# A change to a kernel

A Trainium2 kernel in raw Bass. Each change is traced through the code before it is run; then its result is given, and at the end why.

## The inputs

From the reference program:

~~~python
kernel_name = 'mk_adj_ffn_d1_adj_256_90e4c5'
~~~

The reference program's inputs, by name, type and shape:

~~~text
x: float32 [4096, 256]
adj: float32 [4096, 4096]
L0_gnn_W: float32 [256, 256]
L0_gnn_a: float32 [512]
L0_ffn_Wr: float32 [256, 8]
L0_ffn_br: float32 [8]
L0_ffn_ln_g: float32 [8, 256]
L0_ffn_ln_b: float32 [8, 256]
L0_ffn_W1: float32 [8, 256, 1024]
L0_ffn_b1: float32 [8, 1024]
L0_ffn_W2: float32 [8, 1024, 256]
L0_ffn_b2: float32 [8, 256]
~~~

## The kernel

This version passes the check below. Parts that the changes do not touch are left out, as marked.

~~~python
from contextlib import ExitStack
import concourse.bass as bass
from concourse import mybir
ALU = mybir.AluOpType
ACT = mybir.ActivationFunctionType
F32 = mybir.dt.float32
F16 = mybir.dt.float16
BF16 = mybir.dt.bfloat16
U32 = mybir.dt.uint32
I32 = mybir.dt.int32
P = 128
SLOPE = 0.2
LN_EPS = 1e-5
MASKED = 1.0e15
LOSCALE = 1024.0
PSCALE = 1024.0
def build(nc, x, adj, gnn_w, gnn_a, w_r, b_r, ln_g, ln_b, w1, b1, w2, b2, out):
    N, D = x.shape
    E = w_r.shape[1]
    HID = w1.shape[2]
    T = N // P
    KD = D // P
    HC = HID // P
    G = 4
    GJ = T // G
    GW = GJ * P
    HALF = N // 2
    S = 2
    R = S * P
    REGION = N + R
# ... lines 31 to 36 stand in the diff
    wsplit_dram = nc.dram_tensor("wsplit_dram", [E * CHUNKS, P, 2 * CW], F16, kind="Internal").ap()
    y_dram = nc.dram_tensor("y_dram", [2 * N + FT * R, D], F32, kind="Internal").ap()
    adj_tiles = adj.rearrange("(t p) n -> t p n", p=P)
    x_view = x.rearrange("(t p) d -> p t d", p=P)
    out_view = out.rearrange("(t p) d -> p t d", p=P)
    w1_view = w1.rearrange("e (k p) h -> e k p h", p=P)
    w2_view = w2.rearrange("e (q c p) d -> e q p c d", q=2, p=P)
    y_view = y_dram[0:2 * N, :].rearrange("(t p k) d -> p t (k d)", p=P, k=2)
    with ExitStack() as ctx:
        def sb(name, shape, dt, stack=ctx):
            return stack.enter_context(nc.sbuf_tensor(name, shape, dt))
        def sem(name):
            return ctx.enter_context(nc.semaphore(name))
        def row_like(buffer, start, width):
            return buffer[:, start:start + width]
        tp = [ctx.enter_context(nc.psum_tensor(f"tp{u}", [P, GW], F32)) for u in range(2)]
        acc = [ctx.enter_context(nc.psum_tensor(f"acc{u}", [P, 2 * D], F32)) for u in range(2)]
        xt_ps = ctx.enter_context(nc.psum_tensor("xt_ps", [P, 512], F32))
        rt_ps = ctx.enter_context(nc.psum_tensor("rt_ps", [P, 512], F32))
        x_all = sb("x_all", [P, T, D], F32)
        ident = sb("ident", [P, P], F32)
        top_all = sb("top_all", [P, T, 2], F32)
        gate = sb("gate", [P, 2, T], F32)
        count = sb("count", [P, E], F32)
        table_e = sb("table_e", [1, FT], I32)
        table_row = sb("table_row", [1, FT], I32)
        tail_row = sb("tail_row", [1, E], I32)
        g_cols = sb("g_cols", [P, E, KD], F32)
        b_cols = sb("b_cols", [P, E, KD], F32)
        b1_cols = sb("b1_cols", [P, E, HC], F32)
        front = ExitStack()
        adj_sb = sb("adj_sb", [P, N], F32, front)
        bias_sb = sb("bias_sb", [P, N], BF16, front)
# ... lines 70 to 72 left out
        wh = sb("wh", [P, T, 2, D], F16, front)
# ... lines 74 to 81 left out
        w_r_sb = sb("w_r_sb", [P, KD, E], F32, front)
        b_r_rep = sb("b_r_rep", [P, E], F32, front)
        s_col8 = sb("s_col8", [P, T], F32, front)
        half_neg = sb("half_neg", [P, T], F32, front)
        big = sb("big", [P, 1], F32, front)
# ... lines 87 to 112 left out
        wcat = row_like(sc[1], 0, KD * (D + 2)).rearrange("p (k n) -> p k n", k=KD)
        a_rep = row_like(sc[1], 1024, 2 * D).rearrange("p (k n) -> p k n", k=2)
        wa_rep = row_like(sc[1], 1536, KD * P).rearrange("p (k n) -> p k n", k=KD)
        bst = row_like(sc[1], 2048, T * 6).rearrange("p (t n) -> p t n", t=T)
        mean, var, rstd, s_col, gap = (row_like(sc[1], 2560 + T * k, T) for k in range(5))
        wjunk = row_like(sc[1], 3072, D)
        zrow = sb("zrow", [P, S * ROW], F32, front)
        tb = sb("tb", [1, 3 * E * FT], F32, front)
        iota_t = sb("iota_t", [1, FT], F32, front)
        small = sb("small", [P, 5 * E], F32, front)
        front.close()
        ffn_stack = ExitStack()
# ... lines 125 to 131 stand in the diff
        x_down = sb("x_down", [P, KD * R], F16, ffn_stack)
        hf = sb("hf", [P, HC * R], F32, ffn_stack)
        h_hi = [sb(f"h_hi{u}", [P, HC * R], F16, ffn_stack) for u in range(2)]
        h_lo = [sb(f"h_lo{u}", [P, HC * R], F16, ffn_stack) for u in range(2)]
        y_sb = sb("y_sb", [P, S, D], F32, ffn_stack)
        dump = sb("dump", [P, S], F32, ffn_stack)
# ... lines 138 to 144 stand in the diff
        s_wp = sem("w_chunk_rest_done")
        s_ve1 = sem("ln1_var_eps_done")
        s_ve2 = sem("ln2_var_eps_done")
# ... lines 148 to 154 stand in the diff
        s_apart = sem("carries_a_register_wait")
        s_st = sem("ln_stats_done")
        s_var = sem("ln_var_done")
        s_rstd = sem("rstd_done")
# ... lines 159 to 161 left out
        s_wa = sem("wa_done")
# ... lines 163 to 167 left out
        s_adj = [sem(f"adj_half_loaded{h}") for h in range(2)]
        s_mk = [sem(f"mask_half_done{h}") for h in range(2)]
# ... lines 170 to 173 left out
        s_b = [sem(f"masked_half_done{h}") for h in range(2)]
# ... lines 175 to 202 left out
        s_tail = sem("tails_zeroed")
        s_d = sem("gate_gap_done")
        s_ge = sem("gate_exp_done")
# ... lines 206 to 212 stand in the diff
        s_xh = sem("ffn_x_split")
        s_g1 = sem("ffn_hidden_half_in_psum")
        s_ge1 = sem("ffn_gelu_half_done")
        s_hc = sem("ffn_h_hi_done")
        s_hh = sem("ffn_hidden_split")
        s_g2 = sem("ffn_y_in_psum")
        s_yc = sem("ffn_y_low_added")
# ... lines 220 to 226 stand in the diff
        block = ctx.enter_context(nc.Block())
        def chain(eng, sem_, base):
            n = [0]
            def link(ins):
                n[0] += 1
                ins.then_inc(sem_, 1)
                eng.wait_ge(sem_, base + n[0])
            return link, n
        def apart(eng):
            eng.sem_inc(s_apart, 1)
# ... lines 237 to 263 stand in the diff
                src = w1_view[e, q] if q < 2 else w2_view[e, q - 2]
                dst = wf[q % 2][:, :]
                if q >= 2:
                    dst = dst.rearrange("p (c d) -> p c d", d=D)
                sp.dma_start(dst, src).then_inc(s_wf[q % 2], 16)
            def store_w(e, q):
                sp.wait_ge(s_wsp, CHUNKS * e + q + 1)
                sp.dma_start(wsplit_dram[CHUNKS * e + q], wsp[q % 2][:, :]).then_inc(s_wst[q % 2], 16)
# ... lines 272 to 280 stand in the diff
                    for h in range(2):
                        if not (last and q == CHUNKS - 1):
                            sp.wait_ge(s_mk[h], i + 1)
                            load_adj(i + 1, h)
                    if not (first and q < 2):
                        sp.wait_ge(s_wsp, i - 1)
# ... lines 287 to 292 left out
            with sp.Fori(1, E - 1) as e:
                tile_step(e)
            tile_step(E - 1, last=True)
            store_w(E - 1, CHUNKS - 1)
            for u in range(2):
                sp.wait_ge(s_wst[u], 16 * E * CHUNKS // 2)
            def load_expert(e):
                sp.dma_start(w_sb[:, e * CHUNKS * 2 * CW:(e + 1) * CHUNKS * 2 * CW].rearrange("p (q n) -> p q n", q=CHUNKS),
                             wsplit_dram[e * CHUNKS:(e + 1) * CHUNKS].rearrange("q p n -> p q n")).then_inc(s_wl[e], 16)
            for h in range(2):
                sp.wait_ge(s_mk[h], T)
            load_expert(0)
            sp.wait_ge(s_m, T)
            sp.wait_ge(s_c, T)
            sp.wait_ge(s_relu, T)
# ... lines 308 to 315 stand in the diff
            for u in range(2):
                sp.wait_ge(s_sc[u], 32 * TO)
            sp.wait_ge(s_av, G * T)
            sp.wait_ge(s_slot, T)
# ... lines 320 to 348 stand in the diff
            pool.memset(tri[:, :], 1.0).then_inc(s_ps, 1)
            pool.memset(half_neg[:, :], -0.5).then_inc(s_ps, 1)
            pool.memset(ones[:, :], 1.0).then_inc(s_ps, 1)
            pool.memset(zrow[:, :], 0.0).then_inc(s_ps, 1)
            pool.wait_ge(s_ps, 5)
            pool.affine_select(out=ident[:, :], in_=ident[:, :], compare_op=ALU.not_equal, fill=1.0, base=0,
                               pattern=[[-1, P]], channel_multiplier=1).then_inc(s_pc, 1)
            pool.affine_select(out=tri[:, :], in_=tri[:, :], compare_op=ALU.is_gt, fill=0.0, base=0,
                               pattern=[[1, P]], channel_multiplier=-1).then_inc(s_pc, 1)
            pool.affine_select(out=off_diag[:, :], in_=ones[:, :], compare_op=ALU.not_equal, fill=0.0, base=0,
                               pattern=[[-1, P]], channel_multiplier=1).then_inc(s_pc, 1)
            pool.iota(iota_e[:, :], [[1, E]], base=0, channel_multiplier=0,
                      allow_small_or_imprecise_dtypes=True).then_inc(s_pc, 1)
            pool.iota(count[:, :], [[REGION, E]], base=0, channel_multiplier=0,
                      allow_small_or_imprecise_dtypes=True).then_inc(s_pc, 1)
            pool.iota(iota_t[:, :], [[1, FT]], base=0, channel_multiplier=0,
# ... lines 365 to 374 stand in the diff
            def cast_w(e, q):
                if not (isinstance(e, int) and e == 0 and q < 2):
                    pool.wait_ge(s_wst[q % 2], 16 * (2 * e + q // 2))
                    apart(pool)
                src = w1_view[e, q] if q < 2 else w2_view[e, q - 2]
                dst = wsp[q % 2][:, 0:CW]
                if q >= 2:
                    dst = dst.rearrange("p (c d) -> p c d", d=D)
                pool.dma_start(dst, src).then_inc(s_wc[q % 2], 16)
            def split_w(e, q):
# ... lines 385 to 388 left out
                pool.tensor_tensor(wf[u][:, :], wf[u][:, :], wsp[u][:, 0:CW], ALU.subtract).then_inc(s_wp, 1)
                pool.wait_ge(s_wp, i + 1)
                apart(pool)
                pool.tensor_scalar(wsp[u][:, CW:2 * CW], wf[u][:, :], LOSCALE, 0.0, ALU.mult, ALU.add).then_inc(s_wsp, 1)
            def rstd1(n):
                pool.wait_ge(s_mv1, n + 1)
                apart(pool)
                pool.tensor_scalar(rs1[:, 0:1], mv1[:, 1:2], 1.0, LN_EPS, ALU.mult, ALU.add).then_inc(s_ve1, 1)
                pool.wait_ge(s_ve1, n + 1)
                pool.tensor_tensor(rs1[:, 1:2], rs1[:, 0:1], half_neg[:, 0:1], ALU.pow).then_inc(s_r1, 1)
            def rstd2(n):
                pool.wait_ge(s_mv2, n + 1)
                apart(pool)
                pool.tensor_scalar(rs2[:, 0:1], mv2[:, 1:2], 1.0, LN_EPS, ALU.mult, ALU.add).then_inc(s_ve2, 1)
                pool.wait_ge(s_ve2, n + 1)
                pool.tensor_tensor(rs2[:, 1:2], rs2[:, 0:1], half_neg[:, 0:1], ALU.pow).then_inc(s_r2, 1)
            def copy_row(n, u):
# ... lines 406 to 408 left out
                pool.tensor_copy(row_a[u][:, D:ROW], dest[:, bass.ds(n, 1), 0]).then_inc(s_rows, 1)
                pool.tensor_copy(row_b[u][:, D:ROW], dest[:, bass.ds(n, 1), 1]).then_inc(s_rows, 1)
            def scatter_rows(n, u):
# ... lines 412 to 414 left out
                for k, rows in enumerate((row_a, row_b)):
                    pool.indirect_dma_start(
                        out=rows_dram[:, :], out_offset=bass.IndirectOffsetOnAxis(ap=slot[u][:, k:k + 1], axis=0),
                        in_=rows[u][:, :], in_offset=None).then_inc(s_sc[u], 16)
# ... lines 419 to 439 left out
            with pool.Fori(1, E - 1) as e:
# ... lines 441 to 444 left out
            for u in range(2):
                pool.wait_ge(s_sc[u], 32 * TO)
            pool.wait_ge(s_av, G * T)
# ... lines 448 to 461 stand in the diff
                if within(t, 2, FT):
# ... lines 463 to 469 stand in the diff
                apart(pool)
                for s in range(S):
                    pool.indirect_dma_start(
# ... lines 473 to 486 stand in the diff
        def _(pe):
            pe.wait_ge(s_pc, 7)
            def project_t(i, u):
# ... lines 490 to 492 left out
                for k in range(KD):
                    m = pe.transpose(tp[u][:, k * P:(k + 1) * P], xn[u][:, k * P:(k + 1) * P], ident[:, :])
                m.then_inc(s_xnt_ps, 1)
            def project(i, u):
# ... lines 497 to 500 left out
                for k in range(KD):
                    pe.matmul(tp[u][:, 512:512 + D + 2], xnt[u][:, k * P:(k + 1) * P], wcat[:, k, :],
                              start=(k == 0), stop=(k == KD - 1))
                for k in range(KD):
                    m = pe.matmul(acc[u][:, 0:P], wa_rep[:, k, :], xnt[u][:, k * P:(k + 1) * P],
                                  start=(k == 0), stop=(k == KD - 1))
                m.then_inc(s_wh, 1)
            pe.wait_ge(s_wa, 1)
            def first_step(i, u):
# ... lines 510 to 513 left out
            steps(pe, first_step)
            def p_transpose(i, u, g):
# ... lines 516 to 519 left out
                for c in range(GJ):
                    m = pe.transpose(tp[g % 2][:, c * P:(c + 1) * P], sc[u][:, (GJ * g + c) * P:(GJ * g + c + 1) * P], ident[:, :])
# ... lines 522 to 533 left out
            def router_t(i):
                pe.wait_ge(s_xl, i + 1)
                for k in range(KD):
                    m = pe.transpose(xt_ps[:, k * P:(k + 1) * P], xn[0][:, k * P:(k + 1) * P], ident[:, :])
                m.then_inc(s_xlp, 1)
            def router_mm(i):
# ... lines 540 to 542 left out
                for k in range(KD):
                    m = pe.matmul(rt_ps[:, 0:E], xnt[0][:, k * P:(k + 1) * P], w_r_sb[:, k, :], start=(k == 0), stop=(k == KD - 1))
# ... lines 545 to 549 left out
            def attend(i, u):
# ... lines 551 to 565 left out
                if within(i, 2, T + 1):
                    router_pos(i - 2)
                if within(i, 1, T):
# ... lines 569 to 581 stand in the diff
            def up(t):
                e = expert_of(t)
                pe.wait_ge(s_wr, e + 1)
                pe.wait_ge(s_xh, t + 1)
                for c in range(HC):
                    if c % (HC // 2) == 0 and within(t, 1, FT):
                        pe.wait_ge(s_ge1, 2 * t - 1 + c // (HC // 2))
                    o = tp[c // 4][:, (c % 4) * R:(c % 4 + 1) * R]
                    for k in range(KD):
                        at = e * (CHUNKS * 2 * CW) + k * 2 * CW + c * P
                        w_hi = w_sb[:, bass.ds(at, P)]
                        w_lo = w_sb[:, bass.ds(at + CW, P)]
                        cols = slice(k * R, (k + 1) * R)
                        pe.matmul(o, w_hi, x_hi[:, cols], start=(k == 0), stop=False)
                        pe.matmul(o, w_hi, x_lo[:, cols], start=False, stop=False)
                        m = pe.matmul(o, w_lo, x_down[:, cols], start=False, stop=(k == KD - 1))
                    if c % (HC // 2) == HC // 2 - 1:
                        m.then_inc(s_g1, 1)
            def down(t, u):
                e = expert_of(t)
                pe.wait_ge(s_hh, t + 1)
                if within(t, 1, FT):
                    pe.wait_ge(s_y, t)
                for c in range(HC):
                    w_both = w_blocks[:, bass.ds(e * CHUNKS + 2 + c // 4, 1), :, (c % 4) * D:(c % 4 + 1) * D].rearrange("p a z n -> p (a z) n")
                    w_hi = w_both[:, 0, :]
                    for s in range(S):
                        pe.matmul(acc[s][:, :], h_hi[u][:, c * R + s * P:c * R + (s + 1) * P], w_both,
                                  start=(c == 0), stop=False, skip_group_check=True)
                    for s in range(S):
                        m = pe.matmul(acc[s][:, 0:D], h_lo[u][:, c * R + s * P:c * R + (s + 1) * P], w_hi,
                                      start=False, stop=(c == HC - 1), skip_group_check=True)
                m.then_inc(s_g2, 1)
# ... lines 615 to 641 stand in the diff
                    if within(i, 2, T):
                        act.wait_ge(s_wh, i - 1)
                    act.activation(xnt[u][:, :], tp[u][:, 0:D], ACT.Copy).then_inc(s_xnt, 1)
                if within(i, 1, T):
                    n, v = i - 1, 1 - u
                    act.wait_ge(s_wh, n + 1)
# ... lines 648 to 660 stand in the diff
                act.activation(sc[u][:, 0:HALF], t_row[:, 0:HALF], ACT.Relu, bias=s_col8[:, bass.ds(n, 1)],
                               scale=1.0 - SLOPE).then_inc(s_relu, 1)
            def exps(n, u, h):
                if h == 0:
                    act.wait_ge(s_m, n + 1)
                cols = slice(h * HALF, (h + 1) * HALF)
                act.activation(sc[u][:, cols], sc[u][:, cols], ACT.Exp, bias=neg_m[u][:, 0:1], scale=1.0,
                               accum_out=rsum[u][:, h:h + 1]).then_inc(s_e[h], 1)
            def p_hi(i, g):
# ... lines 670 to 672 left out
                act.activation(pt_hi[g][:, :], tp[g % 2][:, :], ACT.Copy, scale=PSCALE).then_inc(s_hi, 1)
            def router(n):
                act.wait_ge(s_xlp, n + 1)
                act.activation(xnt[0][:, :], xt_ps[:, 0:D], ACT.Copy).then_inc(s_xlt, 1)
            def attend(i, u):
# ... lines 678 to 682 left out
                if within(i, 0, T - 3):
                    mask(i + 2, 0)
# ... lines 685 to 692 left out
                if within(i, 0, T - 3):
                    mask(i + 2, 1)
                if now:
                    p_hi(i, 3)
                if within(i, 0, T - 2):
                    exps(i + 1, 1 - u, 1)
# ... lines 699 to 719 stand in the diff
                e = expert_of(t)
                act.wait_ge(s_xtp, t + 1)
                if within(t, 1, FT):
                    act.wait_ge(s_xh, t)
                for k in range(KD):
                    ins = act.activation(xg[:, k * R:(k + 1) * R], xt_ps[:, k * R:(k + 1) * R], ACT.Identity,
                                         bias=b_cols[:, bass.ds(e, 1), k], scale=g_cols[:, bass.ds(e, 1), k])
                ins.then_inc(s_xg, 1)
            def gelu(t):
                e = expert_of(t)
                for c in range(HC):
                    if c % (HC // 2) == 0:
                        act.wait_ge(s_g1, 2 * t + 1 + c // (HC // 2))
                        if c == 0 and within(t, 1, FT):
                            act.wait_ge(s_hh, t)
                    ins = act.activation(hf[:, c * R:(c + 1) * R], tp[c // 4][:, (c % 4) * R:(c % 4 + 1) * R], ACT.Gelu,
                                         bias=b1_cols[:, bass.ds(e, 1), c])
                    if c % (HC // 2) == HC // 2 - 1:
                        ins.then_inc(s_ge1, 1)
            act.wait_ge(s_tab, 1)
            for u in range(2):
# ... lines 741 to 778 stand in the diff
                    link(dve.tensor_tensor_reduce(wjunk, wcat[:, k, 0:D], a_rep[:, h, :], 1.0, 0.0,
# ... lines 780 to 808 stand in the diff
                if within(n, 2, T):
                    dve.wait_ge(s_t, G * (n - 1))
                dve.scalar_tensor_tensor(out=sc[u][:, HALF:N], in0=t_row[:, HALF:N], scalar=s_col8[:, bass.ds(n, 1)],
                                         in1=t2_row[:, HALF:N], op0=ALU.add, op1=ALU.max).then_inc(s_c, 1)
            def masked(n, u, h):
                if h == 0:
                    for k in range(2):
                        dve.wait_ge(s_mk[k], n + 1)
                    diag = bias_sb[:, bass.ds(n * P, P)]
                    dve.tensor_tensor(diag, diag, off_diag[:, :], ALU.mult).then_inc(s_dg, 1)
# ... lines 819 to 822 left out
                cols = slice(h * HALF, (h + 1) * HALF)
                dve.tensor_tensor_reduce(sc[u][:, cols], sc[u][:, cols], bias_sb[:, cols], 1.0, -3.0e38,
                                         ALU.subtract, ALU.max, mx[:, h:h + 1]).then_inc(s_b[h], 1)
                if h == 1:
                    for k in range(2):
                        dve.wait_ge(s_b[k], n + 1)
                    dve.tensor_scalar(neg_m[u][:, :], mx[:, 0:1], mx[:, 1:2], -1.0, ALU.max, ALU.mult).then_inc(s_m, 1)
            def p_lo(i, g):
                dve.wait_ge(s_hi, G * i + g + 1)
                dve.scalar_tensor_tensor(out=pt_lo[g][:, :], in0=tp[g % 2][:, :], scalar=PSCALE, in1=pt_hi[g][:, :],
                                         op0=ALU.mult, op1=ALU.subtract).then_inc(s_lo, 1)
            LINKS = {1: 5, 2: 1, 4: 5, 5: 2}
            def post(i, u, stage):
                link, n = chain(dve, s_post[stage], i * LINKS.get(stage, 0))
                xi = tile_of(i)
                if stage == 1:
                    dve.wait_ge(s_av, G * i + G)
                    dve.wait_ge(s_e[1], i + 1)
                    link(dve.tensor_scalar(rinv[:, 0:1], rsum[u][:, 0:1], rsum[u][:, 1:2], PSCALE, ALU.add, ALU.mult))
                    link(dve.reciprocal(rinv[:, 1:2], rinv[:, 0:1]))
                    link(dve.scalar_tensor_tensor(out=xi, in0=acc[u][:, 0:D], scalar=rinv[:, 1:2], in1=xi, op0=ALU.mult, op1=ALU.add))
                    link(dve.scalar_tensor_tensor(out=xi, in0=acc[u][:, D:2 * D], scalar=rinv[:, 1:2], in1=xi, op0=ALU.mult,
                                                  op1=ALU.add))
# ... lines 846 to 851 left out
                if stage == 2:
# ... lines 853 to 855 left out
                    dve.tensor_scalar(xn[0][:, :], xi, mv1[:, 0:1], rs1[:, 1:2], ALU.subtract, ALU.mult).then_inc(s_xl, 1)
# ... lines 857 to 861 left out
                if stage == 3:
# ... lines 863 to 866 left out
                    dve.tensor_scalar(row_a[u][:, 0:D], xn[0][:, :], mv2[:, 0:1], rs2[:, 1:2], ALU.subtract,
                                      ALU.mult).then_inc(s_row, 1)
                if stage == 4:
# ... lines 870 to 875 left out
                    dve.tensor_copy(top_all[:, bass.ds(i, 1), :].rearrange("p a d -> p (a d)"), top8[:, 0:2]).then_inc(s_top, 1)
# ... lines 877 to 879 left out
                    dve.tensor_tensor(oh[:, :], oh1[:, :], oh2[:, :], ALU.add).then_inc(s_oh, 1)
# ... lines 881 to 921 left out
            dve.tensor_copy(tail_row[0:1, :], count[0:1, :]).then_inc(s_tail_in, 1)
# ... lines 923 to 936 left out
            ex, row, past = (tb[:, (2 * E + k) * FT:(2 * E + k + 1) * FT] for k in range(3))
# ... lines 938 to 945 left out
            dve.tensor_copy(table_row[0:1, :], row).then_inc(s_tab, 1)
            dve.wait_ge(s_top, T)
            dve.tensor_tensor(gate[:, 0, :], top_all[:, :, 1], top_all[:, :, 0], ALU.subtract).then_inc(s_d, 1)
# ... lines 949 to 952 left out
            for u in range(2):
                dve.wait_ge(s_sc[u], 32 * TO)
            def split_x(t):
                dve.wait_ge(s_xg, t + 1)
# ... lines 957 to 959 left out
                dve.tensor_scalar(x_down[:, :], xg[:, :], 1.0 / LOSCALE, None, ALU.mult).then_inc(s_xc, 1)
                dve.wait_ge(s_xc, 2 * t + 2)
                dve.tensor_tensor(x_lo[:, :], xg[:, :], x_hi[:, :], ALU.subtract).then_inc(s_xh, 1)
            def split_h(t, u):
# ... lines 964 to 968 left out
                dve.tensor_tensor(h_lo[u][:, :], hf[:, :], h_hi[u][:, :], ALU.subtract).then_inc(s_hh, 1)
            def result(t):
                e = dve.value_load(table_e[0:1, bass.ds(t, 1)], min_val=0, max_val=E - 1)
                dve.wait_ge(s_g2, t + 1)
                if within(t, 1, FT):
                    dve.wait_ge(s_ysc, 16 * S * t)
                for s in range(S):
                    dve.scalar_tensor_tensor(out=y_sb[:, s, :], in0=acc[s][:, D:2 * D], scalar=1.0 / LOSCALE,
                                             in1=b2_rep[:, bass.ds(e * D, D)], op0=ALU.mult, op1=ALU.add).then_inc(s_yc, 1)
                dve.wait_ge(s_yc, S * t + S)
                for s in range(S):
                    ins = dve.tensor_tensor(y_sb[:, s, :], acc[s][:, 0:D], y_sb[:, s, :], ALU.add)
                ins.then_inc(s_y, 1)
# ... lines 982 to 985 left out
            def pair(t):
                split_x(t + 1)
                result(t - 1)
                split_h(t, 1)
                split_x(t + 2)
                result(t)
                split_h(t + 1, 0)
            pair(1)
            with dve.Fori(1, FT // 2 - 1) as o:
                pair(2 * o + 1)
            split_x(FT - 1)
            result(FT - 3)
            split_h(FT - 2, 1)
# ... lines 999 to 1020 stand in the diff
    import numpy as _np
    import concourse.bacc as _bacc
    from concourse import mybir as _mybir
# ... lines 1024 to 1035 left out
~~~

## The check

Each version is built for the chip and then run in the instruction-level simulator with its race detector on. The run must end, and the outputs must be finite and agree with the reference within bounds. A version can fail by a data race, a semaphore race, a deadlock, NaN or inf, wrong values, a read of memory that it has not written, or a refusal by the build. The simulator fills memory that was never written with NaN and refuses most reads of bytes that still belong to an earlier tile.

## Change 1, to the kernel above

~~~diff
--- before.py
+++ after.py
@@ -31,6 +31,10 @@
     ROW = D + 1
     CHUNKS = 4
     CW = KD * HID // 2
+    XC = 4
+    TC = T // XC
+    YC = 8
+    YT = T // YC
     FT = 2 * N // R + E - 1
     assert D == 256 and HID == 1024 and E == 8 and CW == 1024 and T % 4 == 0 and FT % 2 == 1
     rows_dram = nc.dram_tensor("rows_dram", [E * REGION, ROW], F32, kind="Internal").ap()
@@ -125,7 +129,7 @@
         w_sb = sb("w_sb", [P, E * CHUNKS * 2 * CW], F16, ffn_stack)
         w_blocks = w_sb[:, :].rearrange("p (b z n) -> p b z n", z=2, n=CW)
         b2_rep = sb("b2_rep", [P, E * D], F32, ffn_stack)
-        xs = sb("xs", [P, S, ROW], F32, ffn_stack)
+        xs = [sb(f"xs{u}", [P, S, ROW], F32, ffn_stack) for u in range(2)]
         xg = sb("xg", [P, KD * R], F32, ffn_stack)
         x_hi = sb("x_hi", [P, KD * R], F16, ffn_stack)
         x_lo = sb("x_lo", [P, KD * R], F16, ffn_stack)
@@ -138,7 +142,7 @@
         dz = sb("dz", [P, S], F32, ffn_stack)
         yidx = [sb(f"yidx{u}", [P, S], U32, ffn_stack) for u in range(2)]
         ffn_stack.close()
-        yb = [sb(f"yb{u}", [P, 2, 2 * D], F32) for u in range(2)]
+        y_all = sb("y_all", [P, T, 2 * D], F32)
         s_sx = sem("s_col_copied")
         s_top = sem("top_logits_kept")
         s_te = sem("table_of_experts_done")
@@ -148,7 +152,8 @@
         s_du = sem("dump_rows_done")
         s_dz = sem("dump_choice_done")
         s_x = [sem(f"x_loaded{c}") for c in range(4)]
-        s_par = sem("params_loaded")
+        s_par = sem("gnn_params_loaded")
+        s_par2 = sem("ffn_params_loaded")
         s_pc = sem("pool_consts")
         s_ps = sem("pool_step")
         s_ds = sem("dve_step")
@@ -206,7 +211,7 @@
         s_wl = [sem(f"w_loaded{e}") for e in range(E)]
         s_wr = sem("w_ready_in_order")
         s_b2 = sem("b2_loaded")
-        s_xs = sem("xs_loaded")
+        s_xs = [sem(f"xs_loaded{u}") for u in range(2)]
         s_xtp = sem("ffn_xt_in_psum")
         s_xg = sem("ffn_xt_scaled")
         s_xc = sem("ffn_x_hi_done")
@@ -220,7 +225,7 @@
         s_y = sem("ffn_y_done")
         s_yi = sem("ffn_index_done")
         s_ysc = sem("y_scattered")
-        s_yb = [sem(f"y_back{u}") for u in range(2)]
+        s_yb = [sem(f"y_back{c}") for c in range(YC)]
         s_cb = sem("first_choice_added")
         s_fin = sem("final_done")
         s_out = sem("out_stored")
@@ -237,27 +242,24 @@
         def within(i, first, last):
             return not isinstance(i, int) or first <= i <= last
         TO = T // 2
-        def steps(eng, body):
+        def steps(eng, body, stops={}):
             for i in range(4):
                 body(i, i % 2)
-            with eng.Fori(2, TO - 1) as o:
-                body(2 * o, 0)
-                body(2 * o + 1, 1)
+            edges = sorted({4, T - 2} | set(stops))
+            for a, b in zip(edges, edges[1:]):
+                if a in stops:
+                    stops[a]()
+                with eng.Fori(a // 2, b // 2) as o:
+                    body(2 * o, 0)
+                    body(2 * o + 1, 1)
             for i in range(T - 2, T + 2):
                 body(i, i % 2)
         @block.sync
         def _(sp):
-            TC = T // 4
-            for c in range(4):
+            sp.dma_start(wcat[:, :, 0:D], gnn_w.rearrange("(k p) n -> p k n", p=P)).then_inc(s_par, 16)
+            sp.dma_start(a_rep[:, :, :], gnn_a.rearrange("(o k d) -> o k d", o=1, k=2).broadcast_to([P, 2, D])).then_inc(s_par, 16)
+            for c in range(XC):
                 sp.dma_start(x_all[:, c * TC:(c + 1) * TC, :], x_view[:, c * TC:(c + 1) * TC, :]).then_inc(s_x[c], 16)
-            params = [
-                (wcat[:, :, 0:D], gnn_w.rearrange("(k p) n -> p k n", p=P)),
-                (a_rep[:, :, :], gnn_a.rearrange("(o k d) -> o k d", o=1, k=2).broadcast_to([P, 2, D])),
-                (w_r_sb[:, :, :], w_r.rearrange("(k p) e -> p k e", p=P)),
-                (b_r_rep[:, :], b_r.rearrange("(o e) -> o e", o=1).broadcast_to([P, E])),
-            ]
-            for dst, src in params:
-                sp.dma_start(dst, src).then_inc(s_par, 16)
             def load_adj(i, h):
                 sp.dma_start(adj_sb[:, h * HALF:(h + 1) * HALF], adj_tiles[i, :, h * HALF:(h + 1) * HALF]).then_inc(s_adj[h], 16)
             def load_w(e, q):
@@ -272,9 +274,11 @@
             load_adj(0, 0)
             load_adj(0, 1)
             with nc.allow_non_contiguous_dma(reason="one column for each partition"):
-                sp.dma_start(g_cols[:, :, :], ln_g.rearrange("e (k p) -> p e k", p=P)).then_inc(s_par, 16)
-                sp.dma_start(b_cols[:, :, :], ln_b.rearrange("e (k p) -> p e k", p=P)).then_inc(s_par, 16)
-                sp.dma_start(b1_cols[:, :, :], b1.rearrange("e (c p) -> p e c", p=P)).then_inc(s_par, 16)
+                sp.dma_start(g_cols[:, :, :], ln_g.rearrange("e (k p) -> p e k", p=P)).then_inc(s_par2, 16)
+                sp.dma_start(b_cols[:, :, :], ln_b.rearrange("e (k p) -> p e k", p=P)).then_inc(s_par2, 16)
+                sp.dma_start(b1_cols[:, :, :], b1.rearrange("e (c p) -> p e c", p=P)).then_inc(s_par2, 16)
+            sp.dma_start(w_r_sb[:, :, :], w_r.rearrange("(k p) e -> p k e", p=P)).then_inc(s_par2, 16)
+            sp.dma_start(b_r_rep[:, :], b_r.rearrange("(o e) -> o e", o=1).broadcast_to([P, E])).then_inc(s_par2, 16)
             def tile_step(e, first=False, last=False):
                 for q in range(CHUNKS):
                     i = CHUNKS * e + q
@@ -308,8 +312,8 @@
             sp.wait_ge(s_add, T)
             load_expert(1)
             sp.wait_ge(s_tail_in, 1)
-            rows = [sp.value_load(tail_row[0:1, k:k + 1], min_val=0, max_val=E * REGION - R) for k in range(E)]
-            for row in rows:
+            for k in range(E):
+                row = sp.value_load(tail_row[0:1, k:k + 1], min_val=0, max_val=E * REGION - R)
                 sp.dma_start(rows_dram[bass.ds(row, R), :].rearrange("(s p) d -> p s d", p=P),
                              zrow[:, :].rearrange("p (s d) -> p s d", s=S)).then_inc(s_tail, 16)
             sp.wait_ge(s_tail, 16 * E)
@@ -320,29 +324,20 @@
             sp.wait_ge(s_tab, 1)
             sp.wait_ge(s_d, 1)
             sp.dma_start(b2_rep[:, :], b2.rearrange("(o e) d -> o (e d)", o=1).broadcast_to([P, E * D])).then_inc(s_b2, 16)
+            for u in range(2):
+                sp.wait_ge(s_xs[u], 16)
             for e in range(E):
                 sp.wait_ge(s_wl[e], 16)
                 sp.sem_inc(s_wr, 1)
                 if e + 2 < E:
                     load_expert(e + 2)
             sp.wait_ge(s_ysc, 16 * S * FT)
-            def load_y(o, u):
-                if not isinstance(o, int):
-                    sp.wait_ge(s_fin, 2 * o + u - 1)
-                sp.dma_start(yb[u][:, :, :], y_view[:, bass.ds((2 * o + u) * 2, 2), :]).then_inc(s_yb[u], 16)
-            def store_out(o, u):
-                sp.wait_ge(s_fin, 2 * o + u + 1)
-                sp.dma_start(out_view[:, bass.ds((2 * o + u) * 2, 2), :], x_all[:, bass.ds((2 * o + u) * 2, 2), :]).then_inc(s_out, 16)
-            load_y(0, 0)
-            load_y(0, 1)
-            with sp.Fori(1, T // 4) as o:
-                store_out(o - 1, 0)
-                load_y(o, 0)
-                store_out(o - 1, 1)
-                load_y(o, 1)
-            store_out(T // 4 - 1, 0)
-            store_out(T // 4 - 1, 1)
-            sp.wait_ge(s_out, 16 * T // 2)
+            for c in range(YC):
+                sp.dma_start(y_all[:, c * YT:(c + 1) * YT, :], y_view[:, c * YT:(c + 1) * YT, :]).then_inc(s_yb[c], 16)
+            for c in range(YC):
+                sp.wait_ge(s_fin, c + 1)
+                sp.dma_start(out_view[:, c * YT:(c + 1) * YT, :], x_all[:, c * YT:(c + 1) * YT, :]).then_inc(s_out, 16)
+            sp.wait_ge(s_out, 16 * YC)
         @block.gpsimd
         def _(pool):
             pool.memset(ident[:, :], 0.0).then_inc(s_ps, 1)
@@ -365,10 +360,12 @@
                       allow_small_or_imprecise_dtypes=True).then_inc(s_pc, 1)
             pool.iota(dest[:, :, :], [[2 * P, T], [1, 2]], base=1, channel_multiplier=2,
                       allow_small_or_imprecise_dtypes=True).then_inc(s_pc, 1)
-            pool.wait_ge(s_var, 1)
-            pool.tensor_scalar(rstd, var, 1.0, LN_EPS, ALU.mult, ALU.add).then_inc(s_ps, 1)
-            pool.wait_ge(s_ps, 6)
-            pool.tensor_tensor(rstd, rstd, half_neg[:, :], ALU.pow).then_inc(s_rstd, 1)
+            for c in range(XC):
+                cols = slice(c * TC, (c + 1) * TC)
+                pool.wait_ge(s_var, c + 1)
+                pool.tensor_scalar(rstd[:, cols], var[:, cols], 1.0, LN_EPS, ALU.mult, ALU.add).then_inc(s_ps, 1)
+                pool.wait_ge(s_ps, 6 + c)
+                pool.tensor_tensor(rstd[:, cols], rstd[:, cols], half_neg[:, cols], ALU.pow).then_inc(s_rstd, 1)
             def scores(n, u):
                 pool.wait_ge(s_relu, n + 1)
                 pool.tensor_tensor(sc[u][:, 0:HALF], sc[u][:, 0:HALF], t2_row[:, 0:HALF], ALU.add).then_inc(s_add, 1)
@@ -448,14 +445,15 @@
             pool.wait_ge(s_d, 1)
             pool.iota(dump[:, :], [[P, S]], base=2 * N + 1, channel_multiplier=1,
                       allow_small_or_imprecise_dtypes=True).then_inc(s_du, 1)
-            def index(t, u):
-                pool.wait_ge(s_xs, 16 * (t + 1))
+            def index(o, u):
+                t = 2 * o + u
+                pool.wait_ge(s_xs[u], 16 * (o + 1))
                 pool.wait_ge(s_du, t + 1)
                 if within(t, 1, FT):
                     pool.wait_ge(s_yi, S * t)
                 for s in range(S):
                     apart(pool)
-                    pool.tensor_scalar(dz[:, s:s + 1], xs[:, s, D:ROW], 0.0, dump[:, s:s + 1], ALU.is_equal, ALU.mult).then_inc(s_dz, 1)
+                    pool.tensor_scalar(dz[:, s:s + 1], xs[u][:, s, D:ROW], 0.0, dump[:, s:s + 1], ALU.is_equal, ALU.mult).then_inc(s_dz, 1)
                 pool.wait_ge(s_dz, S * t + S)
                 apart(pool)
                 pool.tensor_scalar(dump[:, :], dump[:, :], 1.0, float(R), ALU.mult, ALU.add).then_inc(s_du, 1)
@@ -463,7 +461,7 @@
                     pool.wait_ge(s_ysc, 16 * S * (t - 1))
                     apart(pool)
                 for s in range(S):
-                    pool.tensor_scalar(yidx[u][:, s:s + 1], xs[:, s, D:ROW], -1.0, dz[:, s:s + 1], ALU.add, ALU.add).then_inc(s_yi, 1)
+                    pool.tensor_scalar(yidx[u][:, s:s + 1], xs[u][:, s, D:ROW], -1.0, dz[:, s:s + 1], ALU.add, ALU.add).then_inc(s_yi, 1)
             def scatter_y(t, u):
                 pool.wait_ge(s_yi, S * t + S)
                 pool.wait_ge(s_y, t + 1)
@@ -473,14 +471,14 @@
                         out=y_dram[:, :], out_offset=bass.IndirectOffsetOnAxis(ap=yidx[u][:, s:s + 1], axis=0),
                         in_=y_sb[:, s, :], in_offset=None).then_inc(s_ysc, 16)
             index(0, 0)
-            index(1, 1)
+            index(0, 1)
             scatter_y(0, 0)
             with pool.Fori(1, FT // 2) as o:
-                index(2 * o, 0)
+                index(o, 0)
                 scatter_y(2 * o - 1, 1)
-                index(2 * o + 1, 1)
+                index(o, 1)
                 scatter_y(2 * o, 0)
-            index(FT - 1, 0)
+            index(FT // 2, 0)
             scatter_y(FT - 2, 1)
             scatter_y(FT - 1, 0)
         @block.tensor
@@ -569,13 +567,13 @@
                     router_t(i - 1)
             pe.wait_ge(s_whl, T)
             steps(pe, attend)
-            def ffn_t(t):
-                pe.wait_ge(s_xs, 16 * (t + 1))
-                if within(t, 1, FT):
-                    pe.wait_ge(s_xg, t)
+            def ffn_t(o, u):
+                pe.wait_ge(s_xs[u], 16 * (o + 1))
+                if within(2 * o + u, 1, FT):
+                    pe.wait_ge(s_xg, 2 * o + u)
                 for k in range(KD):
                     for s in range(S):
-                        m = pe.transpose(xt_ps[:, k * R + s * P:k * R + (s + 1) * P], xs[:, s, k * P:(k + 1) * P], ident[:, :])
+                        m = pe.transpose(xt_ps[:, k * R + s * P:k * R + (s + 1) * P], xs[u][:, s, k * P:(k + 1) * P], ident[:, :])
                 m.then_inc(s_xtp, 1)
             def expert_of(t):
                 return pe.value_load(table_e[0:1, bass.ds(t, 1)], min_val=0, max_val=E - 1)
@@ -615,27 +613,33 @@
             pe.wait_ge(s_tab, 1)
             for u in range(2):
                 pe.wait_ge(s_sc[u], 32 * TO)
-            ffn_t(0)
+            ffn_t(0, 0)
             up(0)
-            ffn_t(1)
-            def pair(t):
-                up(t)
-                ffn_t(t + 1)
-                down(t - 1, 0)
-                up(t + 1)
-                ffn_t(t + 2)
-                down(t, 1)
-            pair(1)
+            ffn_t(0, 1)
+            def pair(o):
+                up(2 * o + 1)
+                ffn_t(o + 1, 0)
+                down(2 * o, 0)
+                up(2 * o + 2)
+                ffn_t(o + 1, 1)
+                down(2 * o + 1, 1)
+            pair(0)
             with pe.Fori(1, FT // 2 - 1) as o:
-                pair(2 * o + 1)
+                pair(o)
             up(FT - 2)
-            ffn_t(FT - 1)
+            ffn_t(FT // 2, 0)
             down(FT - 3, 0)
             up(FT - 1)
             down(FT - 2, 1)
             down(FT - 1, 0)
         @block.scalar
         def _(act):
+            def mask(n, h):
+                act.wait_ge(s_adj[h], 16 * (n + 1))
+                if within(n, 1, T):
+                    act.wait_ge(s_b[h], n)
+                cols = slice(h * HALF, (h + 1) * HALF)
+                act.activation(bias_sb[:, cols], adj_sb[:, cols], ACT.Relu, bias=big[:, 0:1], scale=-3.0e38).then_inc(s_mk[h], 1)
             def first_step(i, u):
                 if within(i, 0, T - 1):
                     act.wait_ge(s_xnt_ps, i + 1)
@@ -648,13 +652,8 @@
                     act.activation(wh[:, bass.ds(n, 1), 0, :], tp[v][:, 512:512 + D], ACT.Copy).then_inc(s_whh, 1)
                     act.activation(t_row[:, bass.ds(n * P, P)], acc[v][:, 0:P], ACT.Copy).then_inc(s_tr, 1)
                     act.activation(t2_row[:, bass.ds(n * P, P)], acc[v][:, 0:P], ACT.Copy, scale=SLOPE).then_inc(s_tr, 1)
-            steps(act, first_step)
-            def mask(n, h):
-                act.wait_ge(s_adj[h], 16 * (n + 1))
-                if within(n, 1, T):
-                    act.wait_ge(s_b[h], n)
-                cols = slice(h * HALF, (h + 1) * HALF)
-                act.activation(bias_sb[:, cols], adj_sb[:, cols], ACT.Relu, bias=big[:, 0:1], scale=-3.0e38).then_inc(s_mk[h], 1)
+            act.wait_ge(s_ds, 1)
+            steps(act, first_step, {T // 2: lambda: [mask(0, h) for h in range(2)]})
             def relu_branch(n, u):
                 if within(n, 2, T):
                     act.wait_ge(s_t, G * (n - 2) + 2)
@@ -699,21 +698,19 @@
             act.wait_ge(s_s8, 2)
             act.wait_ge(s_tr, 2 * T)
             relu_branch(0, 0)
-            mask(0, 0)
-            mask(0, 1)
             relu_branch(1, 1)
             mask(1, 0)
-            mask(1, 1)
             exps(0, 0, 0)
             exps(0, 0, 1)
+            mask(1, 1)
             steps(act, attend)
             act.wait_ge(s_d, 1)
             act.activation(gate[:, 1, :], gate[:, 0, :], ACT.Exp).then_inc(s_ge, 1)
-            def load_x(t):
-                if not isinstance(t, int):
-                    act.wait_ge(s_yi, S * t)
-                row = act.value_load(table_row[0:1, bass.ds(t, 1)], min_val=0, max_val=E * REGION - R)
-                act.dma_start(xs[:, :, :], rows_dram[bass.ds(row, R), :].rearrange("(s p) d -> p s d", p=P)).then_inc(s_xs, 16)
+            def load_x(o, u):
+                if within(o, 1, FT):
+                    act.wait_ge(s_yi, S * (2 * o + u - 1))
+                row = act.value_load(table_row[0:1, bass.ds(2 * o + u, 1)], min_val=0, max_val=E * REGION - R)
+                act.dma_start(xs[u][:, :, :], rows_dram[bass.ds(row, R), :].rearrange("(s p) d -> p s d", p=P)).then_inc(s_xs[u], 16)
             def expert_of(t):
                 return act.value_load(table_e[0:1, bass.ds(t, 1)], min_val=0, max_val=E - 1)
             def scaled(t):
@@ -741,38 +738,29 @@
                 act.wait_ge(s_sc[u], 32 * TO)
             act.wait_ge(s_tail, 16 * E)
             act.wait_ge(s_av, G * T)
-            load_x(0)
+            load_x(0, 0)
+            load_x(0, 1)
             scaled(0)
-            act.wait_ge(s_yi, S)
-            load_x(1)
-            scaled(1)
-            gelu(0)
-            with act.Fori(2, FT) as t:
-                load_x(t)
-                scaled(t)
-                gelu(t - 1)
+            def pair(o, last=False):
+                scaled(2 * o + 1)
+                gelu(2 * o)
+                load_x(o + 1, 0)
+                scaled(2 * o + 2)
+                gelu(2 * o + 1)
+                if not last:
+                    load_x(o + 1, 1)
+            pair(0)
+            with act.Fori(1, FT // 2 - 1) as o:
+                pair(o)
+            pair(FT // 2 - 1, last=True)
             gelu(FT - 1)
         @block.vector
         def _(dve):
             def tile_of(i):
                 return x_all[:, bass.ds(i, 1), :].rearrange("p a d -> p (a d)")
-            TC = T // 4
-            for c in range(4):
-                dve.wait_ge(s_x[c], 16)
-                with dve.Fori(c * TC, (c + 1) * TC) as i:
-                    dve.bn_stats(bst[:, bass.ds(i, 1), :].rearrange("p a d -> p (a d)"), tile_of(i)).then_inc(s_st, 1)
-            dve.memset(big[:, :], MASKED).then_inc(s_ds, 1)
-            dve.wait_ge(s_st, T)
-            link, n = chain(dve, s_ds, 1)
-            link(dve.tensor_tensor(mean, bst[:, :, 1], bst[:, :, 4], ALU.add))
-            link(dve.tensor_tensor(gap, bst[:, :, 1], bst[:, :, 4], ALU.subtract))
-            link(dve.tensor_tensor(var, bst[:, :, 2], bst[:, :, 5], ALU.add))
-            link(dve.scalar_tensor_tensor(out=gap, in0=gap, scalar=D / 4.0, in1=gap, op0=ALU.mult, op1=ALU.mult))
-            link(dve.tensor_tensor(var, var, gap, ALU.add))
-            dve.tensor_scalar(mean, mean, 0.5, None, ALU.mult).then_inc(s_ds, 1)
-            dve.tensor_scalar(var, var, 1.0 / D, None, ALU.mult).then_inc(s_var, 1)
-            n[0] += 1
-            dve.wait_ge(s_par, 16 * 7)
+            link, n = chain(dve, s_ds, 0)
+            link(dve.memset(big[:, :], MASKED))
+            dve.wait_ge(s_par, 16 * 2)
             dve.wait_ge(s_pc, 7)
             for k in range(KD):
                 for h in range(2):
@@ -780,29 +768,48 @@
                                                   ALU.mult, ALU.add, wcat[:, k, D + h:D + h + 1]))
             for k in range(KD):
                 ins = dve.tensor_scalar(wa_rep[:, k, :], ones[:, :], wcat[:, k, D + 1:D + 2], None, ALU.mult)
-                if k == KD - 1:
-                    ins.then_inc(s_wa, 1)
-            base = 1 + n[0]
-            dve.wait_ge(s_wa, 1)
-            dve.wait_ge(s_rstd, 1)
+            ins.then_inc(s_wa, 1)
+            def moments(c):
+                dve.wait_ge(s_x[c], 16)
+                for i in range(c * TC, (c + 1) * TC):
+                    ins = dve.bn_stats(bst[:, i, :], x_all[:, i, :])
+                link(ins)
+                m, v, g = (buffer[:, c * TC:(c + 1) * TC] for buffer in (mean, var, gap))
+                b = bst[:, c * TC:(c + 1) * TC, :]
+                dve.tensor_tensor(m, b[:, :, 1], b[:, :, 4], ALU.add)
+                dve.tensor_tensor(g, b[:, :, 1], b[:, :, 4], ALU.subtract)
+                link(dve.tensor_tensor(v, b[:, :, 2], b[:, :, 5], ALU.add))
+                link(dve.scalar_tensor_tensor(out=g, in0=g, scalar=D / 4.0, in1=g, op0=ALU.mult, op1=ALU.mult))
+                link(dve.tensor_tensor(v, v, g, ALU.add))
+                dve.tensor_scalar(v, v, 1.0 / D, None, ALU.mult).then_inc(s_var, 1)
+                link(dve.tensor_scalar(m, m, 0.5, None, ALU.mult))
             def first_step(i, u):
                 if within(i, 0, T - 1):
                     if within(i, 2, T):
                         dve.wait_ge(s_xnt_ps, i - 1)
                     dve.tensor_scalar(xn[u][:, :], tile_of(i), mean[:, bass.ds(i, 1)], rstd[:, bass.ds(i, 1)],
                                       ALU.subtract, ALU.mult).then_inc(s_xn, 1)
-                if within(i, 1, T):
-                    n, v = i - 1, 1 - u
+                if within(i, 2, T + 1):
+                    n = i - 2
                     dve.wait_ge(s_whh, n + 1)
-                    dve.tensor_copy(s_col[:, bass.ds(n, 1)], tp[v][:, 512 + D:512 + D + 1]).then_inc(s_sx, 1)
-                    dve.tensor_tensor(wh[:, bass.ds(n, 1), 1, :], tp[v][:, 512:512 + D], wh[:, bass.ds(n, 1), 0, :],
+                    dve.tensor_copy(s_col[:, bass.ds(n, 1)], tp[u][:, 512 + D:512 + D + 1]).then_inc(s_sx, 1)
+                    dve.tensor_tensor(wh[:, bass.ds(n, 1), 1, :], tp[u][:, 512:512 + D], wh[:, bass.ds(n, 1), 0, :],
                                       ALU.subtract).then_inc(s_whl, 1)
-            steps(dve, first_step)
+            def next_moments(c):
+                dve.wait_ge(s_rstd, c)
+                if c < XC:
+                    moments(c)
+            moments(0)
+            next_moments(1)
+            dve.wait_ge(s_wa, 1)
+            steps(dve, first_step, {(c - 2) * TC + 4: lambda c=c: next_moments(c) for c in range(2, XC + 1)})
+            base = n[0]
             dve.wait_ge(s_whl, T)
             dve.wait_ge(s_sx, T)
             dve.tensor_scalar(s_col8[:, :], s_col, 1.0 - SLOPE, None, ALU.mult).then_inc(s_s8, 1)
             dve.wait_ge(s_s8, 1)
             dve.wait_ge(s_wh, T)
+            dve.wait_ge(s_par2, 16 * 5)
             dve.sem_inc(s_s8, 1)
             dve.wait_ge(s_tr, 2 * T)
             def scores(n, u):
@@ -999,22 +1006,17 @@
             result(FT - 2)
             split_h(FT - 1, 0)
             result(FT - 1)
-            def combine(o, u):
-                i = 2 * o + u
-                dve.wait_ge(s_yb[u], 16 * (o + 1))
+            for c in range(YC):
+                dve.wait_ge(s_yb[c], 16)
                 for k in range(2):
-                    for r in range(2):
-                        xi = tile_of(2 * i + r)
-                        ins = dve.scalar_tensor_tensor(out=xi, in0=yb[u][:, r, k * D:(k + 1) * D],
-                                                       scalar=gate[:, k, bass.ds(2 * i + r, 1)], in1=xi,
+                    for r in range(YT):
+                        i = c * YT + r
+                        if k == 1 and r == 0:
+                            dve.wait_ge(s_cb, c + 1)
+                        ins = dve.scalar_tensor_tensor(out=x_all[:, i, :], in0=y_all[:, i, k * D:(k + 1) * D],
+                                                       scalar=gate[:, k, i:i + 1], in1=x_all[:, i, :],
                                                        op0=ALU.mult, op1=ALU.add)
-                        if k == 0 and r == 1:
-                            ins.then_inc(s_cb, 1)
-                            dve.wait_ge(s_cb, i + 1)
-                ins.then_inc(s_fin, 1)
-            with dve.Fori(0, T // 4) as o:
-                combine(o, 0)
-                combine(o, 1)
+                    ins.then_inc(s_cb if k == 0 else s_fin, 1)
 _INS = ["x", "adj", "L0_gnn_W", "L0_gnn_a", "L0_ffn_Wr", "L0_ffn_br", "L0_ffn_ln_g", "L0_ffn_ln_b",
         "L0_ffn_W1", "L0_ffn_b1", "L0_ffn_W2", "L0_ffn_b2"]
 def kernel(**inputs):
~~~

### Trace

1. Hunks in order.
 - Constants XC, TC, YC, YT.
 - `xs` becomes two buffers.
 - `yb` becomes `y_all` [P, T, 2D].
 - `s_par` splits into `s_par` and `s_par2`; `s_xs` becomes two semaphores, `s_yb` eight.
 - `steps` gains `stops`.
 - SP: parameter order, tail rows one at a time, a wait on `s_xs`, whole-chunk y loads and out stores.
 - Pool: rstd in four chunks, `index(o, u)`.
 - PE: `ffn_t(o, u)`, `pair(o)`.
 - ACT: `mask` moved into the first phase, `load_x(o, u)`, `pair`.
 - DVE: chunked `moments`, evacuation one step later, unrolled combine.

2. Sizes. `up` writes four 256-column groups in a `tp` tensor, so GW is at least 1024. Two `tp`, two `acc` and two single-bank tensors fill eight banks, so GW = 1024, T = 32, N = 4096, FT = 39, TC = 8, YT = 4.

3. Does the second `xs` fit?
 - Persistent: 32768+512+256+256+32+156+156+32+64+64+256 = 34552 bytes.
 - FFN: 131072 (`w_sb`) + 8192 + 4112 (`xs`) + 2048 + 3072 + 8192 + 16384 + 2048 + 32 + about 8 = 175160.
 - Total 209712. The Trainium skill's SBUF page gives about 208 KiB usable, 212992 bytes. About 3280 bytes remain, more than small-tensor padding takes. It fits on the printed allocations.

4. `y_all` is allocated after `ffn_stack.close()`, 65536 bytes over the start of `w_sb` (131072). Can it overwrite live weights? SP first does `sp.wait_ge(s_ysc, 16 * S * FT)`. That count needs every scatter, each after its own `s_y`, each after `s_g2` of its own `down`, the last `down` included. Every weight read is behind it, and so are the y_dram writes being loaded.

5. `steps`. Without stops the edges are 4 and 30, giving `Fori(2, 15)`, the old range. DVE stops fall at 4, 12, 20: Fori(2,6), (6,10), (10,15). ACT's stop at 16: (2,8), (8,15). All even, so no body is lost.

6. Does rstd exist before each tile uses it?
 - `next_moments(1)` waits `s_rstd` 1, then does chunk 1; bodies 0 to 3 use chunk 0.
 - Stop 4 waits 2; bodies 4 to 11 use tiles below 16.
 - Stop 12 waits 3; bodies 12 to 19 use tiles below 24.
 - Stop 20 waits 4; bodies 20 to 31 are covered.
 - x chunks are waited by `s_x[c]` inside `moments`, before the same tiles.

7. Same-engine hazards in `moments`. Only the last `bn_stats` is linked. The Trainium skill's PSUM page calls the VectorE queue strict FIFO, while its VectorE page warns that a read after write needs a semaphore or an intervening op. Here the wait is on the completion of a later instruction of that FIFO queue, so the eight rows precede it. `m` and `g` are covered by the link on `v`; each reader of `g` and `v` follows a link. `var` is scaled after its link and signals Pool; mean is linked after.

8. Pool's counts. Five memsets give `s_ps` 5; chunk c makes it 6+c, and the wait is `6 + c`. The pow follows that wait, on slices of width 8 of `half_neg` [P, T]. DVE writes other columns meanwhile. No overlap.

9. `s_ds`. The memset is now linked first, so its value is 1, and ACT waits `s_ds` 1 before `mask` reads `big`. `base = n[0]` is taken after all moments, and now counts the memset, so the old `1 +` goes correctly.

10. Parameters. `s_par` gets two DMAs and DVE waits 32. `s_par2` gets three plus two and DVE waits 80 before `dve.sem_inc(s_s8, 1)`. ACT waits `s_s8` 2 before later use of `b_cols`; PE's router comes after DVE's `s_xl`. Every consumer is behind the wait.

11. Late evacuation. At step i, DVE now reads n = i-2 from `tp[u]`, and n has i's parity, so the tensor is right. i runs 2 to 33, n from 0 to 31: 32 increments of `s_whl` and `s_sx`. Could it stall? Evacuation of i-2 needs ACT's `s_whh` i-1, which needs PE's project(i-2), which needs xn(i-2); none needs a later DVE step. Could PE's project(i) overwrite bank 1 of `tp[u]` first? Formerly evacuation i-2 preceded xn(i); now it follows, so the ordering must come from another wait, such as one in `project`. Those four lines are left out; no printed line shows the fault. Meanwhile transposes of tile i use columns 0 to 255, the other bank, so no collision there.

12. Early `mask(0, h)`. It needs only `s_adj` 16, issued by SP ahead of all dependent work, and `big`. `mask(1, 1)` now follows `exps(0, 0, ...)`, which waits `s_m` 1. That needs `s_b` of tile 0 on both halves, and `s_mk` 1, already signalled. `mask(1, 1)` needed `s_b[1]` anyway. No cycle. Per-half order remains 0, 1, 2.

13. Reuse of `xs[u]`. `load_x(o+1, u)` waits `s_yi` S*(2o+u+1): index of t = 2o+u is complete. PE's read: load t=2 follows `scaled(1)`, hence `s_xtp` 2, past ffn_t(0). Load t=3 follows `scaled(2)`, hence `s_xtp` 3. General: same shape. One load per `s_xs[u]` is in flight, because index waited the previous one.

14. Coverage. ACT: loads 0, 1; pair(17) loads 36, 37; pair(18, last) loads 38, scaled 37 and 38, gelu 36 and 37; then gelu(38). PE: pair(17) ends with ffn_t 37, then 38 explicitly. Pool: o=18 gives 36, 37, then index(19, 0) is 38. All 39 each.

15. FFN deadlock? Load t=4 needs index(1, 0), after scatter_y(0), after result(0), needing split_x(2) and down(0). Scaled(2) precedes load 4 on ACT, and load 2 precedes scaled(2). Load t=5 needs index of 3, after scatter_y(1), result(1), split_x(3): scaled(3) is ahead of it. result(2) needs scatter 1, issued before index 3. It advances.

16. SP's new `s_xs[u]` 16 wait: ACT's first two loads need `s_tab`, `s_sc`, `s_tail`, `s_av`, none produced by SP afterwards. It clears. Both loads share the same waits protecting front memory: tb ends at `s_tab`, zrow at `s_tail`, rows at `s_sc`.

17. Combine. For each c, k=0 writes four tiles and the last increments `s_cb`; k=1 waits c+1 before re-reading. `s_fin` c+1 gates the store, and SP waits 16*8 on `s_out`. The scalar `gate[:, k, i:i+1]` is [P, 1], legal.

18. No printed line yields a failure. The riskiest new accesses are the later `tp[u]` read, whose closing wait in `project` is unseen, and the refill of `xs[u]`, closed by `act.wait_ge(s_yi, S * (2 * o + u - 1))` with `scaled` ahead of it. The forecast is a pass, with remaining risk in hidden waits and the small space margin.

Verdict before the run: it passes the check (chance of passing: 84 in 100).

### Result

The version passed the check.

## Why change 1 passed

A near version failed with a semaphore race:

~~~text
SemaphoreRace: DVE (I-6040) waits for semaphore $112 params_loaded >= 32, which can be met by SP (I-52) (incremented it to 16), SP (I-53) (incremented it to 32) and also by SP (I-53) (incremented it to 32), SP (I-60) (incremented it to 48): on hardware the wait may pass after either.
~~~

From that version to this one:

~~~diff
--- before.py
+++ after.py
@@ -153,5 +153,6 @@
         s_dz = sem("dump_choice_done")
         s_x = [sem(f"x_loaded{c}") for c in range(4)]
-        s_par = sem("params_loaded")
+        s_par = sem("gnn_params_loaded")
+        s_par2 = sem("ffn_params_loaded")
         s_pc = sem("pool_consts")
         s_ps = sem("pool_step")
@@ -274,9 +275,9 @@
             load_adj(0, 1)
             with nc.allow_non_contiguous_dma(reason="one column for each partition"):
-                sp.dma_start(g_cols[:, :, :], ln_g.rearrange("e (k p) -> p e k", p=P)).then_inc(s_par, 16)
-                sp.dma_start(b_cols[:, :, :], ln_b.rearrange("e (k p) -> p e k", p=P)).then_inc(s_par, 16)
-                sp.dma_start(b1_cols[:, :, :], b1.rearrange("e (c p) -> p e c", p=P)).then_inc(s_par, 16)
-            sp.dma_start(w_r_sb[:, :, :], w_r.rearrange("(k p) e -> p k e", p=P)).then_inc(s_par, 16)
-            sp.dma_start(b_r_rep[:, :], b_r.rearrange("(o e) -> o e", o=1).broadcast_to([P, E])).then_inc(s_par, 16)
+                sp.dma_start(g_cols[:, :, :], ln_g.rearrange("e (k p) -> p e k", p=P)).then_inc(s_par2, 16)
+                sp.dma_start(b_cols[:, :, :], ln_b.rearrange("e (k p) -> p e k", p=P)).then_inc(s_par2, 16)
+                sp.dma_start(b1_cols[:, :, :], b1.rearrange("e (c p) -> p e c", p=P)).then_inc(s_par2, 16)
+            sp.dma_start(w_r_sb[:, :, :], w_r.rearrange("(k p) e -> p k e", p=P)).then_inc(s_par2, 16)
+            sp.dma_start(b_r_rep[:, :], b_r.rearrange("(o e) -> o e", o=1).broadcast_to([P, E])).then_inc(s_par2, 16)
             def tile_step(e, first=False, last=False):
                 for q in range(CHUNKS):
@@ -809,4 +810,5 @@
             dve.wait_ge(s_s8, 1)
             dve.wait_ge(s_wh, T)
+            dve.wait_ge(s_par2, 16 * 5)
             dve.sem_inc(s_s8, 1)
             dve.wait_ge(s_tr, 2 * T)
~~~

The easiest place to break was the early wait on the parameters. The old kernel protected it by waiting for all seven loads at once, `dve.wait_ge(s_par, 16 * 7)`. The change lets DVE start after only `wcat` and `a_rep`, with `dve.wait_ge(s_par, 16 * 2)`.

That is sound because only those two loads now increment `s_par`. The other five carry `.then_inc(s_par2, 16)`, so 32 is the full total and no other load can make it up.

The near version kept all seven on `params_loaded`. The message says its wait for 32 can be met by I-52 and I-53, and also by I-53 and I-60; I-60 is likely the first of the other five. The rule comes from the message and from the Trainium skill's DMA page: completion is not FIFO per issuing engine, and when two DMAs in flight share one semaphore, the wait can pass before the earlier one has landed. On a chip the DVE reductions could then read an unfinished `wcat` or `a_rep` (not run).

The late five are met by `dve.wait_ge(s_par2, 16 * 5)`, again the full total of 80. It stands before `dve.sem_inc(s_s8, 1)`, which releases ACT through `act.wait_ge(s_s8, 2)`. The near version lacked that line too.

The trace in hindsight. Step 10 decided it: 32 of 32 on `s_par`, 80 of 80 on `s_par2`. It counted totals but never asked whether the five other loads could meet the wait for 32, which is the reason for the split.

Step 3 is false in "32 + about 8". `dump`, `dz` and the two `yidx` make the 32, and nothing printed adds 8. The FFN sum is 175152, the total 209704, and about 3,100 bytes remain.

Step 11 rested on the left-out lines of `project`, and step 9 on the unseen uses of `base`. The result settles that the space suffices and that the checker finds no race on the `tp[u]` read; it shows nothing of which line orders that read.

To carry over. When a wait for all DMAs on a semaphore is lowered to a wait for the first few, check that every other increment of it is ordered after that wait or after the increments it counts, and that the rest have their own full-count wait before their first reader.
